# Single-input VectorE reductions spread over every double tile of the counting loop, with a wider scratch for their results

A Trainium2 kernel in raw Bass, reviewed for correctness before it was run.

## The reference

~~~python
import numpy as np
import jax
import jax.numpy as jnp
def _softmax(x, axis=-1):
    return jax.nn.softmax(x, axis=axis)
def _gelu(x):
    return jax.nn.gelu(x, approximate=True)
def _silu(x):
    return jax.nn.silu(x)
def _sigmoid(x):
    return jax.nn.sigmoid(x)
def _layernorm(x, axis=-1, eps=1e-05):
    m = jnp.mean(x, axis=axis, keepdims=True)
    v = jnp.var(x, axis=axis, keepdims=True)
    return (x - m) / jnp.sqrt(v + eps)
def _scatter_add(tgt, idx, src, axis=0):
    return tgt.at[idx].add(src)
def _segment_sum(src, seg, n):
    return jax.ops.segment_sum(src, seg, n)
kernel_name = 'mk_gnn_preln_d1_gnn_r8_1a4c0d'
def setup_inputs(seed: int=0):
    np.random.seed(seed)
    _w = jnp.asarray
    def _rec_inputs():
        import jax
        import jax.numpy as jnp
        _gk = jax.random.key(seed)
        x = -0.0005121 + 1.001 * jax.random.normal(jax.random.fold_in(_gk, 1), (6250, 64), jnp.float32)
        _s = jax.random.randint(jax.random.fold_in(_gk, 2), (100000,), 0, 6250, jnp.int32)
        _d = jax.random.randint(jax.random.fold_in(_gk, 3), (100000,), 0, 6250, jnp.int32)
        _loop = jnp.arange(6250, dtype=jnp.int32)
        src = jnp.concatenate([_s, _d, _loop])
        dst = jnp.concatenate([_d, _s, _loop])
        _o = jnp.argsort(dst, stable=True)
        src = src[_o]
        dst = dst[_o]
        edge_attr_64 = -8.16379e-05 + 0.999858 * jax.random.normal(jax.random.fold_in(_gk, 12), (206250, 64), jnp.float32)
        return (x, src, dst, edge_attr_64)
    x, src, dst, edge_attr_64 = _rec_inputs()
    def _L0_gnn_setup():
        import jax, jax.numpy as jnp
        import numpy as np
        N_NODES = 6250
        N_EDGES = 200000
        HID = 64
        key = jax.random.key(seed)
        ks = jax.random.split(key, 8)
        node_feat = jax.random.normal(ks[0], (N_NODES, HID), dtype=jnp.float32)
        edge_feat = jax.random.normal(ks[1], (N_EDGES, HID), dtype=jnp.float32)
        src = jax.random.randint(ks[2], (N_EDGES,), 0, N_NODES, dtype=jnp.int32)
        dst = jax.random.randint(ks[3], (N_EDGES,), 0, N_NODES, dtype=jnp.int32)
        s1 = 1.0 / np.sqrt(HID)
        s2 = 1.0 / np.sqrt(2 * HID)
        W1 = jax.random.uniform(ks[4], (HID, 2 * HID), jnp.float32, -s1, s1)
        b1 = jax.random.uniform(ks[5], (2 * HID,), jnp.float32, -s1, s1)
        W2 = jax.random.uniform(ks[6], (2 * HID, HID), jnp.float32, -s2, s2)
        b2 = jax.random.uniform(ks[7], (HID,), jnp.float32, -s2, s2)
        return {'node_feat': node_feat, 'edge_feat': edge_feat, 'src': src, 'dst': dst, 'W1': W1, 'b1': b1, 'W2': W2, 'b2': b2}
    _L0_gnn_all = _L0_gnn_setup()
    _L0_gnn_in = {k: v for k, v in _L0_gnn_all.items() if k in ('W1', 'b1', 'W2', 'b2')}
    del _L0_gnn_all
    return {'x': x, 'src': src, 'dst': dst, 'edge_attr_64': edge_attr_64, 'L0_gnn_W1': _L0_gnn_in['W1'], 'L0_gnn_b1': _L0_gnn_in['b1'], 'L0_gnn_W2': _L0_gnn_in['W2'], 'L0_gnn_b2': _L0_gnn_in['b2']}
def reference(x, src, dst, edge_attr_64, L0_gnn_W1, L0_gnn_b1, L0_gnn_W2, L0_gnn_b2):
    import jax
    import jax.numpy as jnp
    def _L0_gnn_ref(node_feat, edge_feat, src, dst, W1, b1, W2, b2):
        import jax, jax.numpy as jnp
        import numpy as np
        N_NODES = 6250
        N_EDGES = 200000
        HID = 64
        msg = node_feat[src] + edge_feat
        agg = jax.ops.segment_sum(msg, dst, num_segments=node_feat.shape[0])
        h = jax.nn.relu(agg @ W1 + b1)
        return h @ W2 + b2
    h = jnp.maximum(_layernorm(x, axis=-1), 0.0)
    x = x + _L0_gnn_ref(h, edge_attr_64, src, dst, L0_gnn_W1, L0_gnn_b1, L0_gnn_W2, L0_gnn_b2)
    return x
_drawn_inputs = setup_inputs
def setup_inputs(seed=0):
    import zlib
    import numpy as np
    out = dict(_drawn_inputs(seed))
    spreads = {}
    factors = {'L0_gnn_b1': 7.07, 'L0_gnn_b2': 3.761}
    for name, (base, spread) in spreads.items():
        noise = np.random.default_rng([zlib.crc32(name.encode()), seed]).standard_normal(out[name].shape)
        drawn = base * np.exp(spread * noise) if base else spread * noise
        out[name] = jnp.asarray(drawn.astype(out[name].dtype))
    for name, factor in factors.items():
        out[name] = (out[name] * factor).astype(out[name].dtype)
    return out
~~~

## The kernel before

This version passed the check below.

Parts that the change does not touch are left out, as marked.

~~~python
import numpy as np
import concourse.bass as bass
from concourse import mybir
from contextlib import ExitStack
def build_gnn_layer(nc, x, src, dst, edge, w1, b1, w2, b2, out):
    f32, i32, bf16, f16 = mybir.dt.float32, mybir.dt.int32, mybir.dt.bfloat16, mybir.dt.float16
    ALU = mybir.AluOpType
    ACT = mybir.ActivationFunctionType
    AX = mybir.AxisListType
    P = 128
    N, F = x.shape
    E = dst.shape[0]
    HID = w1.shape[1]
    EPS = 1e-5
    NT = -(-N // P)
    NLAST = N - (NT - 1) * P
    SLOTS = 64
    LAST = NT // 2
    DTS = LAST + 1
    HALF = 56
    assert NT % 2 == 1 and 2 * HALF >= NLAST and HALF % 8 == 0
    ROWP, STEP = 125, 66
    PER = E // ROWP
    PR = PER // STEP
    ROWS = ROWP * PR
    assert ROWS * STEP == E
    ROWS_16, LAST_16 = 112, 96
    CK, KK, W = 18, 2, 24
    CHUNK = P * KK
    RANGE = CK * CHUNK
    SLOT_EDGES = 4
    PIECE = 3
    PIECES = CK // PIECE
    TILES_E = CK * KK
    BATCH = 26
    ROUNDS, STEPS = 5, 15
    HI = 50
    FAR_NODE = -1.0
    LO_SHIFT, LO_BIT, HI_BITS = 9, 0x80, 0x40000000
    LO_STEP = 1 << LO_SHIFT
    H_SCALE = 8192.0
    assert F - 1 < 8 * 8
    BATCHES = [[26, 26, 26, 25, 25], [19, 19, 18]]
    assert sum(BATCHES[0]) == P and sum(BATCHES[1]) == HALF and max(BATCHES[0]) == BATCH
    def batches_of(j):
        return len(BATCHES[j // LAST])
    def batch_pairs(j, b):
        return BATCHES[j // LAST][b]
    def batch_first(j, b):
        return sum(BATCHES[j // LAST][:b])
    def batch_index(j, b):
        return ROUNDS * j + b
    def steps_of(j):
        return 3 * batches_of(j)
    def step_index(j, u):
        return STEPS * j + u
    def step_pairs(j, u):
        pairs = batch_pairs(j, u // 3)
        cuts = [-(-pairs * k // 3) for k in range(4)]
        return cuts[u % 3], cuts[u % 3 + 1]
    def counted_after(n):
        j = min(n // ROUNDS, LAST)
        return step_index(j, 3 * (n - ROUNDS * j) + 2) + 1
    def tiles_in(j):
        return 2 if j < LAST else 1
    def share(number, first, last, turn):
        if not first <= turn <= last:
            return range(0)
        n, t = last - first + 1, turn - first
        return range(number * t // n, number * (t + 1) // n)
    h_dram = nc.dram_tensor("h_rows", (P * NT, F), f32, kind="Internal").ap()
    comb_dram = nc.dram_tensor("comb_rows", (E + SLOTS, 2), i32, kind="Internal").ap()
    ctx = ExitStack()
    with ctx:
        def sb(name, shape, dt=f32):
            return ctx.enter_context(nc.sbuf_tensor(name, shape, dt))
        def ps(name, shape, dt=f32):
            return ctx.enter_context(nc.psum_tensor(name, shape, dt))
        def sem(name):
            return ctx.enter_context(nc.semaphore(name))
        x_sb = sb("x_sb", [P, NT, F])
        h_sb = sb("h_sb", [P, NT, F])
        h_parts = sb("h_parts", [P, NT, 2, F], f16)
        counts = [sb(f"counts{b}", [P, NT, 2 * P], f16) for b in range(2)]
        arena = [counts[b][:, :, :].rearrange("p s q -> p (s q)").bitcast(bf16) for b in range(2)]
        edges = [sb(f"edges{b}", [P, CK, KK * F]) for b in range(SLOT_EDGES)]
        e_hot = [sb(f"e_hot{b}", [P, TILES_E, W]) for b in range(2)]
        lo_hot = [sb(f"lo_hot{b}", [P, BATCH, P], bf16) for b in range(2)]
        hi_hot = [sb(f"hi_hot{b}", [P, BATCH, HI], bf16) for b in range(2)]
        dst_sb = sb("dst_sb", [ROWP, PER + 1], i32)
        comb_sb = arena[0][0:ROWP, 0:4 * PER]
        src_sb = lo_hot[1][:, :, :].rearrange("p i w -> p (i w)")[0:ROWP, 0:2 * PER].bitcast(i32)
        a_eq = arena[0][0:ROWP, 4 * PER:4 * PER + PR * HI]
        assert 4 * PER + PR * HI <= NT * 2 * P and 2 * PER <= BATCH * P
        sq_sb = arena[1][:, 0:2 * NT * F].bitcast(f32).rearrange("p (t f) -> p t f", f=F)
        l_hot = arena[1][0:ROWP, 2 * NT * F:2 * NT * F + PR * P]
        a_lt = arena[1][0:ROWP, 2 * NT * F + PR * P:2 * NT * F + PR * (P + HI)]
        assert 2 * NT * F + PR * (P + HI) <= NT * 2 * P
        agg = arena[0].bitcast(f32)
        comb_words = comb_sb.bitcast(i32).rearrange("p (e q) -> p e q", q=2)[:, :, 0]
        lo_words = e_hot[0][:, :, :].rearrange("p i w -> p (i w)")[:, 0:P].bitcast(i32)
        comb_nodes = comb_sb.bitcast(f32).rearrange("p (e q) -> p e q", q=2)[:, :, 1]
        out_of_order = h_sb[0:ROWP, :, :].rearrange("p t f -> p (t f)")[:, 0:PER]
        first_a = sb("first_a", [ROWP, PR], i32)
        first_b = sb("first_b", [ROWP, PR], i32)
        first_af = sb("first_af", [ROWP, PR, 2], bf16)
        first_bf = sb("first_bf", [ROWP, PR, 2], bf16)
        row_i = sb("row_i", [P, NT], i32)
        row_base = sb("row_base", [P, NT])
        rp_f = sb("rp_f", [P, NT + 1])
        cnt = [sb(f"cnt{b}", [P, 2]) for b in range(2)]
        node_f = sb("node_f", [P, NT + 1])
        g2 = [sb(f"g2_{b}", [P, 2, STEP], i32) for b in range(2)]
        below = [sb(f"below{b}", [P, 2, STEP], bf16) for b in range(2)]
        ell_idx = [sb(f"ell_idx{b}", [P, 2], i32) for b in range(2)]
        ell = [sb(f"ell{b}", [P, 2, SLOTS, 2], i32) for b in range(2)]
        hi_m = [sb(f"hi_m{b}", [P, 2 * SLOTS], bf16) for b in range(2)]
        codes = [sb(f"codes{b}", [P, 2, P, 2], bf16) for b in range(2)]
        r0_f = sb("r0_f", [1, NT])
        r0_i = sb("r0_i", [1, NT], i32)
        dst_rows = [sb(f"dst_rows{b}", [2 * CK, CHUNK], i32) for b in range(2)]
        rel_rows = [sb(f"rel_rows{b}", [2 * CK, CHUNK]) for b in range(2)]
        tile_base = sb("tile_base", [2 * CK, 1])
        rel_sb = [sb(f"rel_sb{b}", [P, 2, CK, KK]) for b in range(2)]
        pad_sb = sb("pad_sb", [SLOTS, 2])
        low_row = sb("low_row", [P, 2, CK])
        win_tab = sb("win_tab", [P, 2, CK, W])
        iota_lo = sb("iota_lo", [P, P], bf16)
        iota_hi = sb("iota_hi", [P, HI], bf16)
        lo_table = sb("lo_table", [P, P], bf16)
        hi_table = sb("hi_table", [P, HI], bf16)
        iota_w = sb("iota_w", [P, W])
        iota_p = sb("iota_p", [P, 1])
        low_raw = sb("low_raw", [P, 20])
        ones = sb("ones", [P, 2 * P])
        ones_b = sb("ones_b", [P, P], bf16)
        wide = sb("wide", [P, 2 * P])
        ident = wide[:, P - 1:2 * P - 1]
        next_a, next_b = wide[:, P:2 * P], wide[:, 0:P]
        ident_b = sb("ident_b", [P, P], bf16)
        unread = sb("unread", [P, 3 * ROUNDS])
        mean = sb("mean", [P, NT])
        shift = sb("shift", [P, NT])
        var = sb("var", [P, NT])
        std = sb("std", [P, NT])
        rstd = sb("rstd", [P, NT])
        eps_col = sb("eps_col", [P, 1])
        w1_sb = sb("w1_sb", [2 * F, HID])
        w2_sb = sb("w2_sb", [HID, F])
        b1_col = sb("b1_col", [HID, 1])
        b2_all = sb("b2_all", [P, F])
        agg_sb = sb("agg_sb", [P, 2 * P])
        hid_sb = sb("hid_sb", [P, 2 * P])
        o_sb = [sb(f"o_sb{b}", [P, 2, F]) for b in range(2)]
        far_w = sb("far_w", [P, 6])
        far_t = sb("far_t", [P, 6])
        far_d = sb("far_d", [P, 3, NT])
        far_c = sb("far_c", [P, 2, 2, CK])
        worst = sb("worst", [P, 1])
        flag_f = sb("flag_f", [1, 1])
        flag_i = sb("flag_i", [1, 1], i32)
        g_dst = sb("g_dst", [P, 1], i32)
        g_src = sb("g_src", [P, 1], i32)
        g_rel = sb("g_rel", [P, 1])
        g_far = sb("g_far", [P, 1])
        g_hot = e_hot[0][:, :, :].rearrange("p i w -> p (i w)")[:, 0:P]
        g_msg = e_hot[1][:, :, :].rearrange("p i w -> p (i w)")[:, 0:2 * F].rearrange("p (m f) -> p m f", m=2)
        count_ps = [ps(f"count_ps{b}", [P, 2, 512]) for b in range(3)]
        sum_ps = [ps(f"sum_ps{b}", [P, 512]) for b in range(2)]
        def hid_ps(f):
            return sum_ps[f % 2][:, 0:2 * P]
        def out_ps(f):
            return sum_ps[f % 2][:, 2 * P:2 * P + 2 * F]
        def codes_ps(j):
            return sum_ps[(j + 1) % 2][:, 3 * P:4 * P].bitcast(bf16)
        def rel_ps(j):
            return sum_ps[j % 2][:, 0:KK * 2 * CK]
        row_ps = sum_ps[0][:, 0:NT]
        shift_ps = sum_ps[LAST % 2][:, 260:261]
        next_ps = sum_ps[LAST % 2][:, 264:264 + NT]
        base_ps = sum_ps[LAST % 2][:, 320:320 + NT]
        worst_ps = sum_ps[(LAST + 1) % 2][:, 3 * P:4 * P]
        SLICES = 4
        CUTS = [NT * s // SLICES for s in range(SLICES + 1)]
        ACT_SLICES = 2
        dst_in, next_in, w_in = sem("dst_in"), sem("next_in"), sem("w_in")
        src_in = sem("src_in")
        x_zero = sem("x_zero")
        x_in = [sem(f"x_in{s}") for s in range(SLICES)]
        const_made, pool_step, dve_step = sem("const_made"), sem("pool_step"), sem("dve_step")
        comb_made, comb_out = sem("comb_made"), sem("comb_out")
        first_made, rows_found, rows_made_idx = sem("first_made"), sem("rows_found"), sem("rows_made_idx")
        mean_made, mean_sub, squared, var_made, std_made, scale_made = (
            sem("mean_made"), sem("mean_sub"), sem("squared"), sem("var_made"), sem("std_made"), sem("scale_made"))
        h_made, h_scaled, h_out, part_made = (
            sem("h_made"), sem("h_scaled"), sem("h_out"), sem("part_made"))
        rest_in_parts = sem("rest_in_parts")
        bias_added = sem("bias_added")
        rows_in = [sem("rows_in0"), sem("rows_in1")]
        below_made, cnt_made, rp_made = sem("below_made"), sem("cnt_made"), sem("rp_made")
        shifted, shift_made = sem("shifted"), sem("shift_made")
        idx_made, r0_set, r0_made = sem("idx_made"), sem("r0_set"), sem("r0_made")
        ell_in = [sem("ell_in0"), sem("ell_in1")]
        matched, turned, codes_made = sem("matched"), sem("turned"), sem("codes_made")
        hots_made, counted, copied = sem("hots_made"), sem("counted"), sem("copied")
        dst_rows_in = [sem("dst_rows_in0"), sem("dst_rows_in1")]
        rel_made, rel_turned, rel_copied, e_hots = sem("rel_made"), sem("rel_turned"), sem("rel_copied"), sem("e_hots")
        edges_in = [sem(f"edges_in{b}") for b in range(SLOT_EDGES)]
        edges_done, sums_done = sem("edges_done"), sem("sums_done")
        agg_copied, hid_made, relu_made = sem("agg_copied"), sem("hid_made"), sem("relu_made")
        rows_made, rows_added = sem("rows_made"), sem("rows_added")
        rows_out = [sem("rows_out0"), sem("rows_out1")]
        far_found, far_read, worst_made, worst_turned, flag_made = (
            sem("far_found"), sem("far_read"), sem("worst_made"), sem("worst_turned"), sem("flag_made"))
        def bc(ap, shape):
            return ap.to_broadcast(shape)
        with nc.Block() as block:
            def x_slice_dmas(s):
                return (CUTS[s] < NT - 1) + 2 * (CUTS[s + 1] == NT)
            row_groups = [slice(0, ROWS_16), slice(ROWS_16, ROWP)]
            last_groups = [slice(0, LAST_16), slice(LAST_16, NLAST)]
            def edge_rows(ap):
                return ap[0:E].rearrange("(p e) -> p e", p=ROWP)
            @block.sync
            def _(sp):
                for rows in row_groups:
                    sp.dma_start(dst_sb[rows, 0:PER], edge_rows(dst)[rows, :]).then_inc(dst_in, 16)
                for rows in row_groups:
                    sp.dma_start(src_sb[rows, :], edge_rows(src)[rows, :]).then_inc(src_in, 16)
                for s in range(SLICES):
                    lo, hi = CUTS[s], CUTS[s + 1]
                    full = min(hi, NT - 1)
                    sp.dma_start(x_sb[:, lo:full, :],
                                 x[lo * P:full * P, :].rearrange("(t p) f -> p t f", p=P)).then_inc(x_in[s], 16)
                    if hi == NT:
                        sp.wait_ge(x_zero, 1)
                        for rows in last_groups:
                            sp.dma_start(x_sb[rows, NT - 1, :], x[(NT - 1) * P:N, :][rows, :]).then_inc(x_in[s], 16)
                def load_edges(j, h, first):
                    t = 2 * j + h
                    if t >= SLOT_EDGES:
                        sp.wait_ge(edges_done, t - SLOT_EDGES + 1)
                    for q in range(PIECES):
                        if j >= 2:
                            spread = step_index(j, q) if h == 1 else step_index(j - 1, STEPS - PIECES + q)
                            sp.wait_ge(counted, spread + 1)
                        c = q * PIECE
# ... lines 248 to 254 left out
                def store_rows(f):
                    sp.wait_ge(rows_added, f + 1)
                    if f < LAST:
                        sp.dma_start(out[2 * f * P:(2 * f + 2) * P, :].rearrange("(h p) f -> p h f", p=P),
                                     o_sb[f % 2][:, :, :]).then_inc(rows_out[f % 2], 16)
                    else:
                        for rows in last_groups:
                            sp.dma_start(out[2 * f * P:N, :][rows, :], o_sb[f % 2][rows, 0, :]
# ... lines 263 to 269 left out
                for j in range(DTS):
                    if j < LAST:
                        sp.wait_ge(r0_made, j + 1)
                        _, firsts = nc.values_load_multi_w_load_instructions(
                            r0_i[0:1, 2 * j:2 * j + 2], engines=[mybir.EngineType.SP], min_val=0, max_val=E - RANGE,
                            skip_runtime_bounds_check_because="held to the last range of edges")
                    else:
                        firsts = [E - RANGE]
                    if j >= 2:
# ... lines 279 to 301 left out
            def _(act):
# ... lines 303 to 348 left out
                def copy_agg(f):
                    act.wait_ge(sums_done, f + 1)
                    act.wait_ge(edges_done, min(2 * f + 2, NT))
                    if f >= 1:
                        act.wait_ge(hid_made, f)
                    cols = 2 * P if f < LAST else 2 * HALF
                    nc.scalar.copy(agg_sb[:, 0:cols], sum_ps[f % 2][:, 0:cols]).then_inc(agg_copied, 1)
                def relu(f):
                    act.wait_ge(hid_made, f + 1)
                    act.wait_ge(w_in, 80)
                    if f >= 1:
                        act.wait_ge(rows_made, f)
                    cols = 2 * P if f < LAST else 2 * HALF
                    nc.scalar.activation(hid_sb[:, 0:cols], hid_ps(f)[:, 0:cols], ACT.Relu,
                                         bias=b1_col[:, 0:1]).then_inc(relu_made, 1)
                def copy_counts(j, u):
                    g = step_index(j, u)
                    act.wait_ge(counted, g + 1)
                    half = P if j < LAST else HALF
                    a, b = step_pairs(j, u)
                    first = batch_first(j, u // 3)
# ... lines 370 to 376 left out
                for j in range(DTS + 1):
# ... lines 378 to 380 left out
                    if j == 0:
                        act.wait_ge(comb_out, 48)
                        act.wait_ge(rows_found, 1)
                    for u in range(steps_of(j) if j < DTS else 0):
                        copy_counts(j, u)
                        if u == 2 and f >= 0:
                            relu(f)
                        if j == 0 and u == 2:
                            take_part()
                        if u == 8:
                            take_rel(j)
                        if u == 8 and j + 1 < DTS:
                            take_codes(j + 1)
                relu(DTS - 2)
# ... lines 395 to 397 left out
            def _(pool):
# ... lines 399 to 456 left out
                def gather_slots(j):
# ... lines 458 to 462 left out
                    for h in range(2):
                        rows = HALF if j == LAST and h == 1 else P
                        nc.gpsimd.indirect_dma_start(
                            out=ell[j % 2][0:rows, h, :, :].rearrange("p s w -> p (s w)"), out_offset=None,
# ... lines 467 to 507 left out
            def _(dve):
# ... lines 509 to 593 left out
                        dve.wait_ge(turned, j - 1)
                    words = ell[j % 2][:, :, :, :].rearrange("p h s w -> p (h s w)")
                    nodes, his = words.bitcast(f32)[:, 1::2], words.bitcast(bf16)[:, 1::4]
                    for h in range(2):
                        at = slice(h * SLOTS, (h + 1) * SLOTS)
                        col = 2 * j + h
                        last = nc.vector.scalar_tensor_tensor(out=hi_m[j % 2][:, at], in0=nodes[:, at],
                                                              scalar=node_f[:, col:col + 1], in1=his[:, at],
                                                              op0=ALU.not_equal, op1=ALU.add)
                    last.then_inc(matched, 1)
                def hots(j, b):
                    n = batch_index(j, b)
                    pairs = batch_pairs(j, b)
                    first = batch_first(j, b)
                    dve.wait_ge(codes_made, j + 1)
                    if n >= 2:
                        dve.wait_ge(counted, counted_after(n - 2))
                    def one(out_ap, table_ap, which, width):
                        return nc.vector.tensor_tensor(
                            out_ap.rearrange("p i (a t) -> p i a t", t=2),
                            bc(table_ap.rearrange("p (o a t) -> p o a t", o=1, t=2), [P, pairs, width // 2, 2]),
                            bc(codes[j % 2][:, which, first:first + pairs, :].rearrange("p i (o t) -> p i o t", o=1),
                               [P, pairs, width // 2, 2]), ALU.is_equal)
                    one(lo_hot[n % 2][:, 0:pairs, :], lo_table[:, :], 0, P)
                    one(hi_hot[n % 2][:, 0:pairs, :], hi_table[:, :], 1, HI).then_inc(hots_made, 1)
                def one_input(n):
                    nc.vector.tensor_reduce(unread[:, n:n + 1], iota_w[:, :], AX.X, ALU.max)
                def edge_hots(m, h):
                    dve.wait_ge(rel_copied, m + 1)
                    t = 2 * m + h
                    if m >= 1:
                        dve.wait_ge(edges_done, t - 1)
                    nc.vector.tensor_tensor(
                        e_hot[h][:, :, :].rearrange("p (c k) w -> p c k w", k=KK),
                        bc(win_tab[:, m // LAST, :, :].rearrange("p c (o w) -> p c o w", o=1), [P, CK, KK, W]),
                        bc(rel_sb[m % 2][:, h, :, :].rearrange("p c (k o) -> p c k o", o=1), [P, CK, KK, W]),
                        ALU.is_equal).then_inc(e_hots, 1)
                def add_rows(f):
                    n = tiles_in(f)
                    dve.wait_ge(rows_made, f + 1)
                    dve.wait_ge(bias_added, f + 1)
                    if f >= 2:
                        dve.wait_ge(rows_out[f % 2], 16 * (f // 2))
                    nc.vector.tensor_tensor(o_sb[f % 2][:, 0:n, :],
                                            out_ps(f)[:, 0:n * F].rearrange("p (h f) -> p h f", f=F),
                                            x_sb[:, 2 * f:2 * f + n, :], ALU.add).then_inc(rows_added, 1)
                def limits():
                    nc.vector.memset(far_t[:, 0:1], float(SLOTS))
                    nc.vector.memset(far_t[:, 5:6], 0.0)
                    for v in range(2):
                        nc.vector.tensor_scalar(far_c[:, v, 0, :], low_row[:, v, :], float(W - 1), iota_p[:, 0:1],
                                                ALU.add, ALU.is_lt)
                        last = nc.vector.tensor_scalar(far_c[:, v, 1, :], low_row[:, v, :], iota_p[:, 0:1], None, ALU.is_le)
                    chain(last)
                    chain(nc.vector.tensor_reduce(far_t[:, 1:5], far_c[:, :, :, :], AX.X, ALU.add))
                    nc.vector.tensor_scalar(far_t[:, 1:5:2], far_t[:, 1:5:2], -float(CHUNK), None, ALU.mult)
                    chain(nc.vector.tensor_scalar(far_t[:, 2:5:2], far_t[:, 2:5:2], float(CHUNK), None, ALU.mult))
                def how_far():
                    dve.wait_ge(far_found, 1)
                    nc.vector.tensor_tensor(far_d[:, 0, :], next_ps, rp_f[:, 0:NT], ALU.subtract)
                    chain(nc.vector.tensor_tensor(far_d[:, 1, :], base_ps, rp_f[:, 0:NT], ALU.subtract))
                    dve.sem_inc(far_read, 1)
                    dve.wait_ge(h_out, 16)
                    dve.wait_ge(next_in, 32)
                    nc.vector.memset(far_w[:, :], 0.0)
                    chain(nc.vector.tensor_tensor(out_of_order, dst_sb[:, 0:PER], dst_sb[:, 1:PER + 1], ALU.is_gt))
                    nc.vector.tensor_reduce(far_w[0:ROWP, 5:6], out_of_order, AX.X, ALU.max)
                    chain(nc.vector.tensor_tensor(far_d[:, 2, :], far_d[:, 0, :], far_d[:, 1, :], ALU.subtract))
                    nc.vector.tensor_reduce(far_w[:, 0:1], far_d[:, 0, :], AX.X, ALU.max)
                    nc.vector.tensor_reduce(far_w[:, 1:3], far_d[:, 1:3, 0:NT - 1], AX.X, ALU.max)
                    chain(nc.vector.tensor_copy(far_w[:, 3:5], far_d[:, 1:3, NT - 1]))
                    chain(nc.vector.tensor_tensor(far_w[:, :], far_w[:, :], far_t[:, :], ALU.subtract))
                    nc.vector.tensor_reduce(worst[:, :], far_w[:, :], AX.X, ALU.max).then_inc(worst_made, 1)
                def make_flag():
                    dve.wait_ge(worst_turned, 1)
                    chain(nc.vector.tensor_reduce(flag_f[:, :], worst_ps[0:1, :], AX.X, ALU.max))
                    chain(nc.vector.tensor_scalar(flag_f[:, :], flag_f[:, :], 0.0, 1.0, ALU.max, ALU.min))
                    nc.vector.tensor_copy(flag_i[:, :], flag_f[:, :]).then_inc(flag_made, 1)
                nc.vector.memset(x_sb[:, NT - 1, :], 0.0).then_inc(x_zero, 1)
                nc.vector.memset(eps_col[:, :], EPS)
                find_rows()
                pack_src()
                take_rows()
                for s in range(ACT_SLICES):
                    find_mean(s).then_inc(mean_made, 1)
                for s in range(ACT_SLICES, SLICES - 1):
                    subtract_mean(s)
                count_below(0)
                set_pointers(0)
                subtract_mean(SLICES - 1)
                for s in range(SLICES):
                    variance(s)
                count_below(1)
                set_pointers(1)
                match(0)
                normalize()
                dve.wait_ge(const_made, 3)
                for j in range(DTS):
                    for b in range(batches_of(j)):
                        hots(j, b)
                        if j < 3 and b in ((1, 3, 4), (0, 2, 3), (0, 2, 3))[j]:
                            one_input(batch_index(j, b))
                        if j == 0 and b == 2:
                            rest_of_h()
                        if b == 0 and j >= 1:
                            edge_hots(j - 1, 0)
                        if b == 1 and j >= 1:
                            edge_hots(j - 1, 1)
                        if b == 2 and j + 1 < DTS:
                            match(j + 1)
                        if b == min(3, batches_of(j) - 1) and j >= 2:
                            add_rows(j - 2)
                        if b == 4 and j == LAST - 2:
                            dve.wait_ge(shifted, 1)
                            nc.vector.tensor_copy(ell_idx[LAST % 2][0:HALF, 1:2], shift_ps[0:HALF, :]).then_inc(shift_made, 1)
                        if b == (1 if j + 2 < LAST else 0) and j + 2 < DTS:
                            count_below(j + 2)
                        if b == (2 if j + 2 < LAST else 1) and j + 2 < DTS:
                            set_pointers(j + 2)
                edge_hots(DTS - 1, 0)
                limits()
                how_far()
                add_rows(DTS - 2)
                make_flag()
                add_rows(DTS - 1)
            @block.tensor
            def _(pe):
                pe.wait_ge(first_made, 1)
                for k in range(PR):
                    nc.tensor.matmul(row_ps, l_hot[:, k * P:(k + 1) * P], a_eq[:, k * HI:k * HI + NT],
                                     start=(k == 0), stop=False, skip_group_check=True)
                for k in range(PR):
                    last = nc.tensor.matmul(row_ps, ones_b[0:ROWP, :], a_lt[:, k * HI:k * HI + NT],
                                            start=False, stop=(k == PR - 1), skip_group_check=True)
                last.then_inc(rows_found, 1)
                pe.wait_ge(const_made, 2)
                def turn_codes(j):
                    pe.wait_ge(matched, j + 1)
                    if j >= 1:
                        pe.wait_ge(codes_made, j)
                    if j >= 3:
                        pe.wait_ge(rows_added, j - 2)
                    los = ell[j % 2][:, :, :, :].rearrange("p h s w -> p (h s w)").bitcast(bf16)[:, 0::4]
                    nc.tensor.transpose(codes_ps(j)[:, 0:P], los, ident_b[:, :])
                    nc.tensor.transpose(codes_ps(j)[:, P:2 * P], hi_m[j % 2][:, :], ident_b[:, :]).then_inc(turned, 1)
                def turn_rel(j):
                    n = tiles_in(j) * CK
                    pe.wait_ge(rel_made, j + 1)
                    if j >= 1:
                        pe.wait_ge(rel_copied, j)
                    if j >= 2:
                        pe.wait_ge(rows_added, j - 1)
                    for k in range(KK):
                        last = nc.tensor.transpose(rel_ps(j)[:, k * 2 * CK:k * 2 * CK + n],
                                                   rel_rows[j % 2][0:n, k:CHUNK:KK], ident[0:n, 0:n])
                    last.then_inc(rel_turned, 1)
                def count(j, u):
                    g = step_index(j, u)
                    n = batch_index(j, u // 3)
                    if u % 3 == 0:
                        pe.wait_ge(hots_made, n + 1)
                    if g >= 3:
                        pe.wait_ge(copied, g - 2)
                    a, b = step_pairs(j, u)
                    for i in range(b - a):
                        for h in range(2):
                            rows = slice(h * SLOTS, (h + 1) * SLOTS)
                            last = nc.tensor.matmul(count_ps[u % 3][:, h, i * NT:(i + 1) * NT],
                                                    lo_hot[n % 2][rows, a + i, :], hi_hot[n % 2][rows, a + i, 0:NT],
                                                    start=True, stop=True)
                    last.then_inc(counted, 1)
                def sum_cols(m):
                    return 2 * P if m < LAST else 2 * HALF
                parts = h_parts[:, :, :, :].rearrange("p s a f -> p s (a f)")
                def node_sums(m, his):
                    cols = sum_cols(m)
                    last = None
                    for s in his:
                        last = nc.tensor.matmul(sum_ps[m % 2][:, 0:cols], parts[:, s, :],
                                                counts[m % 2][:, s, 0:cols], start=(s == 0), stop=False,
                                                skip_group_check=True)
                    return last
                def edge_sums(m, h, tiles):
                    t = 2 * m + h
                    for i in tiles:
                        c, k = i // KK, i % KK
                        if i == 0:
                            pe.wait_ge(edges_in[t % SLOT_EDGES], 16 * PIECES * (t // SLOT_EDGES + 1))
                            pe.wait_ge(e_hots, t + 1)
                        low = h * P + lows[m // LAST][c]
                        half = slice(k * F, (k + 1) * F)
                        last = nc.tensor.matmul(sum_ps[m % 2][half, low:low + W],
                                                edges[t % SLOT_EDGES][:, c, k * F:(k + 1) * F], e_hot[h][:, i, :],
                                                start=False, stop=False, skip_group_check=True)
                        if i == TILES_E - 1:
                            last.then_inc(edges_done, 1)
                raw = [31 * (c // 4) + 8 * (c % 4) - 8 for c in range(CK)]
                lows = [[min(max(r, 0), P - W) for r in raw],
                        [min(max(r + NLAST - (31 * 4 + 16), 0), P - W) for r in raw]]
                def hidden(f):
                    cols = 2 * P if f < LAST else 2 * HALF
                    pe.wait_ge(agg_copied, f + 1)
                    if f >= 1:
# ... lines 797 to 799 left out
                def rows(f):
                    pe.wait_ge(relu_made, f + 1)
                    for h in range(tiles_in(f)):
                        n = P if f < LAST else NLAST
                        last = nc.tensor.matmul(out_ps(f)[0:n, h * F:(h + 1) * F], hid_sb[:, h * P:h * P + n], w2_sb[:, :],
                                                start=True, stop=True)
                    last.then_inc(rows_made, 1)
                NODES = [0, 17, 17, 33, 33, 49]
                assert NODES[-1] == NT
                turn_codes(0)
                for j in range(DTS + 1):
                    m, f = j - 1, j - 2
                    for v in range(ROUNDS):
                        for u in range(3 * v, 3 * v + 3):
                            if j < DTS and u < steps_of(j):
                                count(j, u)
                        if f >= 0 and v == 0:
                            if f == 0:
                                pe.wait_ge(w_in, 80)
                            hidden(f)
                        if f >= 0 and v == 1:
                            rows(f)
                        if m >= 0:
# ... lines 823 to 835 left out
                            last = node_sums(m, range(NODES[v], NODES[v + 1]))
                            if v % 2 == 1 and v // 2 < tiles_in(m):
                                edge_sums(m, v // 2, range(TILES_E))
                            if v == ROUNDS - 1:
                                last.then_inc(sums_done, 1)
                        if v == 2 and j + 1 < DTS:
                            turn_codes(j + 1)
                        if v == 2 and j < DTS:
                            turn_rel(j)
                        if j == LAST - 2 and v == 3:
                            pe.wait_ge(rp_made, DTS)
                            pe.wait_ge(codes_made, LAST)
                            pe.wait_ge(rel_copied, LAST - 1)
                            nc.tensor.matmul(shift_ps[0:P - HALF, :], ident[:, HALF:P], rp_f[:, NT - 1:NT],
                                             start=True, stop=True).then_inc(shifted, 1)
                        if j == LAST and v == 3:
                            pe.wait_ge(r0_set, LAST)
                            pe.wait_ge(rel_copied, DTS)
                            nc.tensor.matmul(next_ps, next_a, rp_f[:, 0:NT], start=True, stop=False)
                            nc.tensor.matmul(next_ps, next_b, rp_f[:, 1:NT + 1], start=False, stop=True)
                            nc.tensor.matmul(base_ps, ones[0:1, 0:P], r0_f[0:1, :], start=True, stop=True
                                             ).then_inc(far_found, 1)
                        if j == DTS and v == 2:
                            pe.wait_ge(worst_made, 1)
                            pe.wait_ge(rows_added, DTS - 1)
# ... lines 861 to 869 left out
        G_TILES = E // P
        G_TWICE = (G_TILES + 1) * P - E
        def col(ap, lo):
            return ap[bass.ds(lo, P)].rearrange("(p o) -> p o", o=1)
        def rows_in_tile(t):
            return P if t < NT - 1 else NLAST
        with nc.If(anew):
            with nc.Block() as block:
# ... lines 878 to 988 left out
def kernel(**inputs):
# ... lines 990 to 994 left out
    for name in names:
        a = np.ascontiguousarray(inputs[name])
        arrays[f"in_{name}"] = a
        args.append(nc.dram_tensor(f"in_{name}", a.shape, mybir.dt.from_np(a.dtype), kind="ExternalInput").ap())
    args.append(nc.dram_tensor("out_0", inputs["x"].shape, mybir.dt.float32, kind="ExternalOutput").ap())
# ... lines 1000 to 1002 left out
~~~

## The change

Between the two-input one-hot compares of the counting loop, the kernel places a short VectorE reduction with one SBUF input, so that the interface VectorE shares with GpSimd is free for a moment. The earlier version did this only in the first three double tiles. This version does it at three batches of every double tile, or two in the short last one. The scratch `unread` grows so that each reduction keeps a column of its own.

~~~diff
--- before.py
+++ after.py
@@ -137,9 +137,9 @@
         wide = sb("wide", [P, 2 * P])
         ident = wide[:, P - 1:2 * P - 1]
         next_a, next_b = wide[:, P:2 * P], wide[:, 0:P]
         ident_b = sb("ident_b", [P, P], bf16)
-        unread = sb("unread", [P, 3 * ROUNDS])
+        unread = sb("unread", [P, ROUNDS * DTS])
         mean = sb("mean", [P, NT])
         shift = sb("shift", [P, NT])
         var = sb("var", [P, NT])
         std = sb("std", [P, NT])
@@ -690,9 +690,9 @@
                 dve.wait_ge(const_made, 3)
                 for j in range(DTS):
                     for b in range(batches_of(j)):
                         hots(j, b)
-                        if j < 3 and b in ((1, 3, 4), (0, 2, 3), (0, 2, 3))[j]:
+                        if b in ((1, 3, 4) if j == 0 else (0, 2, 3)):
                             one_input(batch_index(j, b))
                         if j == 0 and b == 2:
                             rest_of_h()
                         if b == 0 and j >= 1:
~~~

## The check

The check is the build for the chip, then a run in the instruction-level simulator with its race detector on. The run must end, and the outputs must be finite and agree with the reference within bounds. The ways it can end:

A. it passes
B. a data race: two accesses to the same memory (SBUF, PSUM or DRAM) that nothing orders, a PSUM bank conflict among them
C. a semaphore race: a wait that different increments can meet, or an increment or clear that is not ordered with a wait and can change what the wait sees
D. deadlock or hang: instructions wait on each other for ever, whether the build finds the cycle, the simulator stops, or the run times out
E. NaN or inf turns up in an output or on the way
F. wrong values: finite, but they differ from the reference by more than the check allows
G. a read of memory that was never written or still holds another tile's data, or an access out of bounds
H. the build refuses the kernel: no space, an operand or instruction that the hardware rules do not allow, or a check of the builder such as low-precision accumulation
I. the chip stops the program with an error

## The review, before the run

**What changes.** `one_input(n)` issues `tensor_reduce(unread[:, n:n+1], iota_w[:, :], AX.X, ALU.max)`. The guard loses `j < 3`, and `unread` goes from 15 to `ROUNDS * DTS` columns. No wait, increment or other operand moves.

**Index range.** N = 6250 gives NT = 49, LAST = 24, DTS = 25, so `unread` has 125 columns. `batch_index(j, b)` is 5j + b. For j = 1..23 there are five batches and b takes 0, 2, 3, so the index is at most 118. For j = 24, `BATCHES[1]` has three entries, so only b = 0 and 2 fire, at columns 120 and 122. In bounds. The old width of 15 would have failed from j = 3, but the allocation changed with the guard.

**Guard parse.** `b in ((1, 3, 4) if j == 0 else (0, 2, 3))` selects a tuple and then tests membership. For j = 0, 1, 2 it yields the same batches as before.

**Races on `unread`.** Only VectorE writes it, each column once (3 + 69 + 2 = 74 writes). In the code shown, nothing reads it. Safe.

**Races on `iota_w`.** It is read in full, with the same shape as before. `dve.wait_ge(const_made, 3)` stands ahead of the loop, and the old version already made this read at j = 0. The new exposure is a write to `iota_w` after j = 2, which the earlier reads might have preceded. None of the aliases listed (`lo_words`, `g_hot`, `g_msg`, `comb_sb`, `src_sb`, `a_eq`, `sq_sb`, `agg`) overlays it. The recomputation under `nc.If(anew)` is a later block. Part of the Pool code is hidden, so this is the place that deserves the least trust. A constant table rewritten mid-kernel would be odd.

**Semaphores.** `one_input` carries no `then_inc`, so `hots_made`, `e_hots`, `matched`, `rows_added` and `dve_step` keep their counts. It has no wait either, so it cannot add an edge to a cycle. It sits after `hots(j, b)`, whose last instruction already carries `hots_made`, so TensorE's release does not depend on it.

**Same-engine hazards.** An extra instruction between two VectorE instructions does not shorten any distance between a write and its read. `match`, `count_below` and `set_pointers` keep their own order and waits.

**PSUM.** The reduction touches none. Delaying VectorE does not open a bank overlap, because the ordering is by semaphore:
- `add_rows(j - 2)` waits on `rows_made`.
- The next TensorE write to that bank waits on `rows_added`, in `turn_codes` (`j - 2`) and `turn_rel` (`j - 1`).
- At j = 24, where `turn_codes` is not called, `turn_rel(24)` waits for 23, which covers `add_rows(22)` before `next_ps` is written.

**SBUF space.** The change adds 440 bytes per partition. The large items are:
- `x_sb`, `h_sb` and `h_parts`: 37,632
- `counts`: 50,176
- `edges`: 36,864
- `e_hot`: 6,912
- `lo_hot` and `hi_hot`: 18,512
- `dst_sb`: 6,604

With the small tensors the total comes to about 182,800 bytes before padding. The Trainium skill's SBUF page gives about 208 KiB usable on trn2, or 212,992 bytes. Padding about a hundred tensors costs a few KiB at most, so it fits.

**Operand rules.** A max over 24 fp32 elements into an fp32 `[P, 1]` column at a 4-byte offset is the instruction that was already accepted. It has one SBUF input, so it cannot be the instruction with two inputs in different quadrants that the VectorE page ties to hangs. The operands of `hots` beside it all start at partition 0.

**Port lock.** The SBUF page says `tensor_reduce` on trn2 never takes the pair shared with GpSimd, so it cannot block the gathers.

**Numerics and run length.** No output depends on `unread`. Sixty-five more short reductions cost little time.

Chances: A 96%, B 1%, C 0.3%, D 0.5%, E 0.2%, F 0.4%, G 0.6%, H 0.9%, I 0.1%.

Forecast: A

## The result

The version passed the check. It also gave the right result on a Trainium2 chip.

## An earlier try

An earlier version of this change failed with a data race:

~~~text
RaceCondition: Single-core race (core 0)
WRITE(unread) without proper synchronization with prior op WRITE(unread) which is DVE instruction #58, but this WRITE is only synchronized with DVE instructions through #50.
Prior Instruction I-4636 : DVE TensorReduce out=[dt.float32@unread_set:[[25, 128], [1, 1]]] in=[dt.float32@iota_w_set:[[24, 128], [1, 24]]] op=AluOpType.max axis=AxisListType.X 
Current Instruction I-4641 : DVE TensorReduce out=[dt.float32@unread_set:[[25, 128], [1, 1]]] in=[dt.float32@iota_w_set:[[24, 128], [1, 24]]] op=AluOpType.max axis=AxisListType.X 
~~~

From that version to this one:

~~~diff
--- before.py
+++ after.py
@@ -132,19 +132,19 @@
         iota_w = sb("iota_w", [P, W])
         iota_p = sb("iota_p", [P, 1])
         low_raw = sb("low_raw", [P, 20])
         ones = sb("ones", [P, 2 * P])
         ones_b = sb("ones_b", [P, P], bf16)
         wide = sb("wide", [P, 2 * P])
         ident = wide[:, P - 1:2 * P - 1]
         next_a, next_b = wide[:, P:2 * P], wide[:, 0:P]
         ident_b = sb("ident_b", [P, P], bf16)
-        unread = sb("unread", [P, DTS])
+        unread = sb("unread", [P, ROUNDS * DTS])
         mean = sb("mean", [P, NT])
         shift = sb("shift", [P, NT])
         var = sb("var", [P, NT])
         std = sb("std", [P, NT])
         rstd = sb("rstd", [P, NT])
         eps_col = sb("eps_col", [P, 1])
         w1_sb = sb("w1_sb", [2 * F, HID])
         w2_sb = sb("w2_sb", [HID, F])
         b1_col = sb("b1_col", [HID, 1])
@@ -686,19 +686,19 @@
                 count_below(1)
                 set_pointers(1)
                 match(0)
                 normalize()
                 dve.wait_ge(const_made, 3)
                 for j in range(DTS):
                     for b in range(batches_of(j)):
                         hots(j, b)
                         if b in ((1, 3, 4) if j == 0 else (0, 2, 3)):
-                            one_input(j)
+                            one_input(batch_index(j, b))
                         if j == 0 and b == 2:
                             rest_of_h()
                         if b == 0 and j >= 1:
                             edge_hots(j - 1, 0)
                         if b == 1 and j >= 1:
                             edge_hots(j - 1, 1)
                         if b == 2 and j + 1 < DTS:
                             match(j + 1)
                         if b == min(3, batches_of(j) - 1) and j >= 2:
~~~

## Which parts matter

Each of these was run through the same check:

- the change without its part at lines 141 to 141 (from `unread = sb("unread", [P, 3 * ROUNDS])`) of the kernel before: was refused by the build ("IndexError: slice (Some(15), Some(16), None) for dimension 1 is out of range [0, 15] for [128, 15] /   line 1000, in kernel: build_gnn_layer(nc, *args) /   line 507, in build_gnn_layer: @block.vector")
- the change without its part at lines 694 to 694 (from `if j < 3 and b in ((1, 3, 4), (0, 2, 3), (0, 2, 3))[j]:`) of the kernel before: passed the check

## Why

**Columns of `unread`.** This is the place that decides the result. Each `one_input(n)` writes one column, `unread[:, n:n+1]`, on VectorE, with no wait before it and no increment after it. The call itself does not order one such write after the one before, so two writes to the same column are unordered, even though one engine issues both, unless some other wait between them covers the first.

The call `one_input(batch_index(j, b))` rules that out. `batch_index` is `ROUNDS * j + b`. b is at most 4 in the first 24 double tiles and at most 2 in the last, so the index differs for every (j, b). There are 3 + 69 + 2 = 74 writes, each to its own column.

**The small slip, shown by a run.** The earlier try called `one_input(j)` with `unread` of width `DTS`. Three batches of one double tile then shared a column. The detector refused it as a write to `unread` after an earlier write to `unread`, where the later one was synchronized only through DVE instruction #50 and the earlier one was #58.

The code explains why the waits do not help. `hots` waits with `dve.wait_ge(counted, counted_after(n - 2))`. TensorE reaches that count only after `pe.wait_ge(hots_made, ...)` for batch n − 2. The wait therefore covers VectorE's work up to the compares of batch n − 2. A reduction placed after the compares of batch n − 1 lies beyond it.

The reported pair fits batches 3 and 4 of the first double tile, where only `hots(0, 4)` stands between the two reductions. Its two waits and two compares, then the reduction, would account for the step from I-4636 to I-4641 if waits are numbered too. The report does not name the trip, so this remains a reading.

**Width of `unread`.** The guard edit needs the width edit. With DTS = 25 the new width is 125, and the largest index used is 122 (j = 24, b = 2). Without the width edit, the build stopped with an IndexError on slice 15 to 16 of `[128, 15]`. That is `batch_index(3, 0)`, the first call that the old guard excluded. Without the guard edit, the wider scratch alone passed.

**Guard.** `b in ((1, 3, 4) if j == 0 else (0, 2, 3))` needs its outer parentheses, because without them the conditional would choose between a membership test and a non-empty tuple that is always true. As written, j = 0, 1 and 2 get the batches they had before. The variant without parentheses was not run. By the code, it would call the reduction at every batch from j = 1, still with distinct columns.

**`iota_w`.** The reductions now read it much later in the kernel. `dve.wait_ge(const_made, 3)` stands ahead of the loop, and none of the printed aliases overlays `iota_w`. Part of the Pool code is left out, but the pass shows that the detector found no unordered write to it.

**Semaphores.** `one_input` waits on nothing and increments nothing. Counts for `hots_made`, `e_hots`, `matched` and `rows_added` stay as they were, and no new wait exists that could close a cycle. The reduction follows the compare that increments `hots_made`, so the release of TensorE for that batch does not depend on it.

**Not settled.** The runs show correctness only. Whether the added reductions free the interface for GpSimd, or save any time, appears in no result above.

## On a chip

The kernel also gave the right result on a Trainium2 chip, so correctness there rests on that run and not on the simulator alone. What the simulator pass leaves open is the timing: the Trainium skill, in "SBUF — State Buffer", says that on trn2 `tensor_reduce` never contends for the port pair shared with GpSimd, but nothing shown measures what the added reductions gain.

## The review in hindsight

The forecast was right. The deciding step was "Only VectorE writes it, each column once (3 + 69 + 2 = 74 writes)", together with the index bound of 122 against 125 columns. The remark that "The old width of 15 would have failed from j = 3" is what the run without the width edit showed, at slice 15.

There is one real gap. The review closes `unread` with "nothing reads it. Safe" and never says why "each column once" matters. That a single engine writes a buffer nobody reads does not clear it: the earlier try met both conditions and still failed as a write-after-write race on VectorE. The paragraph on same-engine hazards looks only at distances between a write and its read, and leaves out two writes to one place. The missing argument was in the code. The wait in `hots` does not reach the reduction after the compares of batch n − 1, so that wait does not make it safe for neighbouring batches to share a column.

## What to carry to other kernels

When an instruction is repeated inside a loop only for its side effect, check where its unused result lands. Two writes to the same bytes by VectorE need a wait or an explicit drain between them that covers the first write, or separate destinations; here the race detector refused such a pair, with waits between them that did not reach the first, although nothing in the code shown reads the bytes. Compute the largest index over all trips against the new width, because a guard that lets more trips through can index past a scratch sized for the old one. To see what a wait covers, follow it back to the last instruction on this engine that its signal depends on.
